# A change to a kernel

A Trainium2 kernel in raw Bass. Each change is traced through the code before it is run; then its result is given, and at the end why.

## The inputs

From the reference program:

~~~python
kernel_name = 'mk_macaron_d1_jaxref_r8_3975e0'
_drawn_inputs = setup_inputs
def setup_inputs(seed: int=0):
    np.random.seed(seed)
    _w = jnp.asarray
    def _L0_attn_setup():
        import jax, jax.numpy as jnp
        import numpy as np
        HEADS = 16
        KV_HEADS = 4
        DIM_HEAD = 128
        DIM = 256
        ROPE_BASE = 10000.0
        def rotate_half(t):
            t1, t2 = jnp.split(t, 2, axis=-1)
            return jnp.concatenate((-t2, t1), axis=-1)
        def apply_rotary(t, cos, sin):
            return t * cos + rotate_half(t) * sin
        key = jax.random.key(seed)
        ks = jax.random.split(key, 6)
        b, n = (4, 128)
        s = 1.0 / np.sqrt(DIM)
        x = jax.random.normal(ks[0], (b, n, DIM), dtype=jnp.float32)
        Wq = jax.random.normal(ks[1], (DIM, HEADS * DIM_HEAD), dtype=jnp.float32) * s
        Wk = jax.random.normal(ks[2], (DIM, KV_HEADS * DIM_HEAD), dtype=jnp.float32) * s
        Wv = jax.random.normal(ks[3], (DIM, KV_HEADS * DIM_HEAD), dtype=jnp.float32) * s
        Wo = jax.random.normal(ks[4], (HEADS * DIM_HEAD, DIM), dtype=jnp.float32) * s
        head_scale = 1.0 + 0.02 * jax.random.normal(ks[5], (1, HEADS, 1, 1), dtype=jnp.float32)
        return {'x': x, 'Wq': Wq, 'Wk': Wk, 'Wv': Wv, 'Wo': Wo, 'head_scale': head_scale}
    _L0_attn_in = _L0_attn_setup()
    def _L0_ffn_setup():
        import jax, jax.numpy as jnp
        import numpy as np
        D_MODEL = 256
        D_EXPERT = 1024
        EPS = 1e-08
        def ternary_quant(w):
            scale = jnp.mean(jnp.abs(w)) + EPS
            q = jnp.clip(jnp.round(w / scale), -1.0, 1.0) * scale
            return w + jax.lax.stop_gradient(q - w)
        key = jax.random.key(seed)
        k_x, k_up, k_gate, k_down = jax.random.split(key, 4)
        std_in = 1.0 / np.sqrt(D_MODEL)
        std_exp = 1.0 / np.sqrt(D_EXPERT)
        return {'x': jax.random.normal(k_x, (4, 256, D_MODEL), dtype=jnp.float32), 'W_up': jax.random.normal(k_up, (D_EXPERT, D_MODEL), dtype=jnp.float32) * std_in, 'W_gate': jax.random.normal(k_gate, (D_EXPERT, D_MODEL), dtype=jnp.float32) * std_in, 'W_down': jax.random.normal(k_down, (D_MODEL, D_EXPERT), dtype=jnp.float32) * std_exp}
    _L0_ffn_in = _L0_ffn_setup()
    _d = {'L0_attn_x': _L0_attn_in['x'], 'L0_attn_Wq': _L0_attn_in['Wq'], 'L0_attn_Wk': _L0_attn_in['Wk'], 'L0_attn_Wv': _L0_attn_in['Wv'], 'L0_attn_Wo': _L0_attn_in['Wo'], 'L0_attn_head_scale': _L0_attn_in['head_scale'], 'L0_ffn_W_up': _L0_ffn_in['W_up'], 'L0_ffn_W_gate': _L0_ffn_in['W_gate'], 'L0_ffn_W_down': _L0_ffn_in['W_down']}
    _x0 = _d['L0_attn_x']
    _d['L0_attn_x'] = jax.random.normal(jax.random.fold_in(jax.random.key(seed), 1), (16, 256, 256), dtype=_x0.dtype)
    del _x0
    return _d
def setup_inputs(seed=0):
    import zlib
    import numpy as np
    out = dict(_drawn_inputs(seed))
    spreads = {}
    factors = {}
    for name, (base, spread) in spreads.items():
        noise = np.random.default_rng([zlib.crc32(name.encode()), seed]).standard_normal(out[name].shape)
        drawn = base * np.exp(spread * noise) if base else spread * noise
        out[name] = jnp.asarray(drawn.astype(out[name].dtype))
    for name, factor in factors.items():
        out[name] = (out[name] * factor).astype(out[name].dtype)
    return out
~~~

## The kernel

This version passes the check below. Parts that the changes do not touch are left out, as marked.

~~~python
from contextlib import ExitStack
import numpy as np
import concourse.bass as bass
from concourse import mybir
F32 = mybir.dt.float32
F16 = mybir.dt.float16
ALU = mybir.AluOpType
ACT = mybir.ActivationFunctionType
AX = mybir.AxisListType
BATCH, SEQ, D = 16, 256, 256
HEADS, KV, DH = 16, 4, 128
E = 1024
TOK = BATCH * SEQ
P = 128
DC = D // P
FC = E // P
TILE = 512
TILES = TOK // TILE
SUB = TILE // P
# ... lines 20 to 30 left out
def program(nc, x, wq, wk, wv, wo, hscale, wu, wg, wd, cos_t, sin_t, out):
    ctx = ExitStack()
    with ctx:
        def sb(name, shape, dt):
            return ctx.enter_context(nc.sbuf_tensor(name, shape, dt))
        def pb(name):
            return ctx.enter_context(nc.psum_tensor(name, [P, 512], F32))
        def sem(name):
            return ctx.enter_context(nc.semaphore(name))
        X = sb("X", [P, TOK // P * D], F32)
# ... lines 41 to 51 left out
        ARENA = sb("ARENA", [P, 8192], F32)
        RQ, RO = ARENA[:, 0:4096], ARENA[:, 4096:8192]
        OH = ARENA[:, 0:2048].bitcast(F16)
        OL = ARENA[:, 2048:4096].bitcast(F16)
        XN7 = ARENA[:, 4096:5120].rearrange("p (t c s d) -> p t c s d", t=2, c=DC, s=2)
# ... lines 57 to 59 left out
        SCR = sb("SCR", [P, 9216], F32)
        RU, RG, RD = X[:, 4096:6144], X[:, 6144:8192], SCR[:, 4096:6144]
        RK, RV = SCR[:, 7168:8192], SCR[:, 8192:9216]
# ... lines 63 to 65 left out
        SG, H32 = pieces(0, 1024, F32, 2), pieces(1024, 2048, F32, 2)
        HH, HL = pieces(2048, 3072, F16, 4), pieces(3072, 4096, F16, 4)
        XN = SCR[:, 6144:7168].rearrange("p (t c s d) -> p t c s d", t=2, c=DC, s=2)
        M1, M2 = pieces(0, 1024, F32, 2), pieces(1024, 2048, F32, 2)
        QF, KF = pieces(3072, 4096, F32, 2), pieces(4096, 5120, F32, 2)
        VH, VL = (ARENA[:, lo:lo + 512].bitcast(F16).rearrange("p (g n) -> p g n", g=2) for lo in (6656, 7168))
        EX = SCR[:, 5632:7168].rearrange("p (b n) -> p b n", b=2)
        PR = ARENA[:, 5120:6656].bitcast(F16).rearrange("p (b n) -> p b n", b=2)
        PT = SCR[:, 7168:8704].bitcast(F16).rearrange("p (b k n) -> p b k n", b=2, k=12)
        XN2 = SCR[:, 8704:9216].rearrange("p (c s d) -> p c s d", c=DC, s=2)
        COS = sb("COS", [P, 256], F32)
        SIN = sb("SIN", [P, 256], F32)
        ST = sb("ST", [P, 4, 6], F32)
# ... lines 79 to 84 stand in the diff
        PSUMS = sb("PSUMS", [P, 4], F32)
        FSC = sb("FSC", [P, 4], F32)
        FHALF = sb("FHALF", [P, 4], F32)
        FNEG = sb("FNEG", [P, 4], F32)
# ... lines 89 to 93 left out
        PMAX = sb("PMAX", [P, 16], F32)
        PM4 = sb("PM4", [P, P], F32)
# ... lines 96 to 99 left out
        AFAC = sb("AFAC", [P, 4], F32)
# ... lines 101 to 105 left out
        RS = sb("RS", [P, 2, 4], F32)
# ... lines 107 to 112 left out
        xin = [sem(f"x_in{i}") for i in range(4)]
        ffn_raw = [sem(f"ffn_raw{i}") for i in range(3)]
        attn_raw, hs_in, tab_in = sem("attn_raw"), sem("hs_in"), sem("tab_in")
        consts = sem("consts_ready")
        neghalf = sem("neghalf_ready")
        ones = sem("ones_ready")
        f_part = [sem(f"f_partial{i}") for i in range(3)]
        tern = [sem(f"ternary_ready{i}") for i in range(3)]
        f_tot, f_sc, less = (sem(n) for n in ("f_total", "f_scales", "tern_cmp"))
        a_sc_dve = sem("a_scale_steps")
# ... lines 123 to 130 stand in the diff
                                            "down_done", "y_done", "x_done")} for l in range(2)]
        half_done, out_done = sem("last_sums_half_done"), sem("out_done")
        proj, swap, mul, add, v_hi, v_lo = (
            sem(n) for n in ("proj_done", "rope_swapped", "rope_mul", "rope_add", "v_hi", "v_lo"))
        s_done, mx, ex, rcp, pn = (
            sem(n) for n in ("scores_done", "max_done", "exp_done", "recip_done", "probs_normed"))
        pt_t = [sem(f"probs_turned{i}") for i in range(2)]
        p_hi, p_lo, o_done, oh, ol = (
            sem(n) for n in ("probs_hi", "probs_lo", "o_done", "o_hi", "o_lo"))
        w_done, x2, a_st, a_mv, a_ve, a_rs, a_xn, a_hi, a_lo, a_x = (
            sem("at_" + n) for n in ("wo_done", "x2", "stats", "meanvar", "vareps", "rstd", "xn", "hi", "lo", "turned"))
        xv = x.rearrange("b (t p) d -> p (b t) d", p=P)
        ov = out.rearrange("b (t p) d -> p (b t) d", p=P)
        XV = X[:, :].rearrange("p (j d) -> p j d", d=D)
        def wait(eng, s, value):
            if not isinstance(value, int) or value > 0:
                eng.wait_ge(s, value)
        def wait_alone(eng, s, value):
            if not isinstance(value, int):
                value = eng.to_reg(value)
                eng.wait_ge(consts, 5)
            eng.wait_ge(s, value)
        BLOCKS = ((0, 128), (128, 384))
        flat = lambda a: a[:, :, :].rearrange("p c n -> p (c n)")
# ... lines 155 to 163 stand in the diff
                cut = lambda a: a[:, :, q * 256:(q + 1) * 256]
                return cut(raw.rearrange("p (c e) -> p c e", c=DC)), cut(t)
# ... lines 166 to 181 stand in the diff
            return XXB[:, bass.ds(2 * n, 2), part * 512 + c * SEQ:part * 512 + (c + 1) * SEQ]
        def x_rows(b, part, c, lo=0, size=SEQ):
            return XX[:, bass.ds(b * 1024 + (part * 512 + c * SEQ + lo), size)]
        def batches(eng, body):
            body(0)
            body(1)
            with eng.Fori(2, BATCH) as b:
                body(b)
            body(BATCH)
        def for_tiles(eng, body):
            body(0)
            with eng.Fori(1, TILES) as n:
                body(n)
        block = ctx.enter_context(nc.Block())
        @block.sync
        def _(sp):
# ... lines 198 to 203 left out
            sp.dma_start(RK, wk.rearrange("(c p) e -> p c e", p=P)).then_inc(attn_raw, 16)
            sp.dma_start(RV, wv.rearrange("(c p) e -> p c e", p=P)).then_inc(attn_raw, 16)
            sp.dma_start(RQ, wq.rearrange("(c p) e -> p c e", p=P)).then_inc(attn_raw, 16)
            sp.dma_start(RO, wo.rearrange("(h p) d -> p h d", p=P)).then_inc(attn_raw, 16)
            def turn_norm(q, tile, turned):
                if isinstance(q, int):
                    sp.wait_ge(ln_lo, q)
                else:
                    ready = sp.to_reg(q)
                    sp.wait_ge(consts, 5)
                    sp.wait_ge(ln_lo, ready)
                sp.dma_start_transpose(XX[:, bass.ds(tile * 2048, 2048)].rearrange("p (k n) -> p k n", n=P),
                                       NHL[:, :, :, :].rearrange("p t m n -> p (t m n)")).then_inc(ln_x[turned], 16)
# ... lines 217 to 235 left out
            def batch(b):
                for i in range(PAIRS):
                    if real(b, i, 3):
                        e, par = PAIRS * b + i - 3, (i - 3) % 2
                        if isinstance(e, int):
                            sp.wait_ge(p_lo, e + 1)
                            wait(sp, o_done, e - 1)
# ... lines 243 to 254 left out
            with sp.Fori(0, TILES - 1) as n:
                sp.wait_ge(ff[1]["x_done"], n * SUB + SUB)
                sp.dma_start(ov[:, bass.ds(n * SUB, SUB), :], XV[:, bass.ds(n * SUB, SUB), :]).then_inc(out_done, 16)
            for half in range(2):
                j = TOK // P - SUB + 2 * half
                sp.wait_ge(ff[1]["x_done"], j + 2)
# ... lines 261 to 263 left out
        def _(gp):
            gp.memset(NEGHALF[:, :], -0.5).then_inc(neghalf, 1)
            gp.memset(PMAX[:, :], 0.0).then_inc(consts, 1)
            gp.memset(IDF[:, :], 0.0).then_inc(consts, 1)
            gp.memset(MASK[:, :], 0.0).then_inc(consts, 1)
            gp.wait_ge(consts, 3)
            gp.affine_select(out=IDF[:, :], in_=IDF[:, :], compare_op=ALU.not_equal, fill=1.0, base=0,
                             pattern=[[-1, P]], channel_multiplier=1).then_inc(consts, 1)
            gp.affine_select(out=MASK[:, P:2 * P], in_=MASK[:, P:2 * P], compare_op=ALU.is_ge, fill=MASKED, base=0,
                             pattern=[[-1, P]], channel_multiplier=1).then_inc(consts, 1)
            gp.memset(ONES[:, :], 1.0).then_inc(ones, 1)
            gp.memset(PM4[:, :], 0.0).then_inc(ones, 1)
            def rstd(q):
                wait(gp, ln_xn, 4 * q)
                wait_alone(gp, ln_mv, 4 * q + 4)
# ... lines 279 to 291 stand in the diff
            def rope_add(r, m, dst, scored):
                wait(gp, s_done, scored)
                gp.wait_ge(mul, r + 1)
                gp.tensor_tensor(dst, M1[:, m, :], M2[:, m, :], ALU.add).then_inc(add, 1)
            def rows_rstd(e):
                wait_alone(gp, a_mv, 2 * e + 2)
                gp.tensor_scalar(VE[:, 0:2], MV[:, 0:2, 1], 1.0 / LNS ** 2, EPS / LNS ** 2, ALU.mult, ALU.add).then_inc(a_ve, 1)
                gp.wait_ge(a_ve, e + 1)
                gp.tensor_tensor(RSTD[:, 0:2], VE[:, 0:2], NEGHALF[:, 0:2], ALU.pow).then_inc(a_rs, 1)
            def norm(e, par):
                wait_alone(gp, rcp, e + 1)
                for hh in range(2):
                    for blk, (lo, hi) in enumerate(BLOCKS):
                        c, lo, hi = 2 * hh + blk, 384 * hh + lo, 384 * hh + hi
                        last = gp.tensor_scalar(EX[:, par, lo:hi], EX[:, par, lo:hi], RI[:, par, c:c + 1], PS, ALU.mult, ALU.mult)
                last.then_inc(pn, 1)
            def batch(b):
                for i in range(PAIRS):
# ... lines 310 to 312 left out
                    if real(b, i, 0):
                        if k == 0:
                            if isinstance(b, int) and b + i == 0:
                                gp.wait_ge(ff[0]["down_done"], FC * TILES - 2)
                            rope_add(r - 1, 1 - m, KF[:, g, :], 8 * u - 8)
                        if isinstance(b, int) and b + i == 0:
                            gp.wait_ge(ff[0]["down_done"], FC * TILES)
# ... lines 320 to 322 left out
                    if i == 0 and ends(b) is not None:
                        rows_rstd(ends(b))
                    if isinstance(b, int) and (b, i) == (0, 1):
                        rstd(2 * TILES - 1)
# ... lines 327 to 339 stand in the diff
            act.dma_start(COS[:, :], cos_t).then_inc(tab_in, 16)
            act.dma_start(SIN[:, :], sin_t).then_inc(tab_in, 16)
            def first_hi():
# ... lines 343 to 384 stand in the diff
                act.copy(NHL2[:, 0, :], XN2.rearrange("p c s d -> p (c s d)")).then_inc(a_hi, 1)
            act.wait_ge(neghalf, 1)
            act.activation(WARM[:, 0:1], NEGHALF[:, 0:1], ACT.Silu)
            act.wait_ge(ffn_raw[0], 16)
            act.activation(flat(TU), RU, ACT.Abs, accum_out=PSUMS[:, 0:1]).then_inc(f_part[0], 1)
            first_hi()
# ... lines 391 to 401 stand in the diff
                    last = act.copy(M2[d:d + 64, m, :], PJ[m][s:s + 64, :])
                last.then_inc(swap, 1)
            def batch(b):
                for i in range(PAIRS):
                    g, k = divmod(i, 4)
                    u, t = 2 * b + g, PAIRS * b + i
                    if real(b, i, 0):
                        r, m = 5 * u + 1 + k, (5 * g + 1 + k) % 2
                        if k == 0:
                            act.wait_ge(proj, 6 * u + 1)
                            if isinstance(b, int) and b + i == 0:
                                act.wait_ge(ff[0]["hl_done"], FC * TILES - 1)
                            rope_swap(r - 1, 1 - m)
                        act.wait_ge(proj, 6 * u + 2 + k)
                        if isinstance(b, int) and b + i == 0:
                            act.wait_ge(ff[0]["hl_done"], FC * TILES)
# ... lines 418 to 420 left out
                    if real(b, i, 2):
                        e, par = t - 2, i % 2
                        wait(act, p_lo, e - 1)
                        for hh in range(2):
                            act.wait_ge(mx, 2 * e + hh + 1)
                            for blk, (lo, hi) in enumerate(BLOCKS):
                                c = 2 * hh + blk
                                last = act.activation(EX[:, par, 384 * hh + lo:384 * hh + hi], SBK[hh][:, lo:hi], ACT.Exp, bias=NM[:, par, c:c + 1],
                                                      scale=-1.0, accum_out=RS[:, par, c:c + 1])
                            last.then_inc(ex, 1)
                    if real(b, i, 3):
                        e, par = t - 3, (i - 3) % 2
                        act.wait_ge(pn, e + 1)
                        wait(act, pt_t[par], 16 * (4 * b + (i - 3) // 2))
                        act.copy(PR[:, par, 0:768], EX[:, par, :]).then_inc(p_hi, 1)
                    if k == 3 and real(b, i, 0):
                        act.wait_ge(proj, 6 * u + 6)
                        wait(act, o_done, 4 * u - 4)
                        act.mul(VH[:, g, :], RB[:, :], VS).then_inc(v_hi, 1)
                    if real(b, i, 5):
                        e = t - 5
                        act.wait_ge(o_done, e + 1)
                        h = 2 * ((i - 5) % PAIRS) * SEQ
                        act.mul(OH[:, h:h + 2 * SEQ], OB[(i - 5) % 2][:, :], 1.0 / PS).then_inc(oh, 1)
# ... lines 445 to 453 stand in the diff
                for s in range(SUB):
                    pe.wait_ge(ln_xn, s + 1)
                for c in range(DC):
                    for s in range(SUB):
                        last = pe.transpose(TB[c][:, s * P:(s + 1) * P], XN[:, s // 2, c, s % 2, :], IDF[:, :])
                    last.then_inc(ln_t0, 1)
            def keep_warm(times):
                for _ in range(times):
                    pe.matmul(GB[1][:, 0:P], IDF[:, :], IDF[:, :], start=True, stop=True)
            def total(i):
                if i == 0:
                    pe.wait_ge(ones, 1)
# ... lines 466 to 469 left out
            def largest():
                pe.wait_ge(ones, 2)
                pe.wait_ge(a_part, 11)
                pe.transpose(TB[0][:, 0:P], PM4[:, :], IDF[:, :]).then_inc(a_turn, 1)
            def largest_everywhere():
                pe.wait_ge(a_diag, 2)
                pe.matmul(AMAX, ONES[:, :], AMD[:, :], start=True, stop=True).then_inc(a_tot, 1)
            def up(layer, n, f):
# ... lines 478 to 482 left out
                wait(pe, s["silu_done"], j - 1)
# ... lines 484 to 492 left out
                wait(pe, s["h_done"], j - 1)
# ... lines 494 to 498 left out
            def down(layer, n, f):
# ... lines 500 to 502 left out
                if f == 0:
                    wait(pe, s["x_done"], SUB * n - SUB // 2 if not isinstance(n, int) or n > 0 else 0)
# ... lines 505 to 509 left out
                for sub in range(SUB):
                    if f == 0 and sub == SUB // 2:
                        wait(pe, s["x_done"], SUB * n)
# ... lines 513 to 518 left out
                last.then_inc(s["down_done"], 1)
            def pairs(dst, lh, ll, rh, rl, n, start, stop):
                todo = [(l, r, c) for l, r in ((lh, rh), (lh, rl), (ll, rh)) for c in range(n)]
                for x, (l, r, c) in enumerate(todo):
# ... lines 523 to 525 left out
            def project_qk(dst, wh, wl, h0, b):
                for hh in range(2):
                    w = slice((h0 + hh) * DH, (h0 + hh + 1) * DH)
                    last = pairs(dst[:, hh * SEQ:(hh + 1) * SEQ], lambda c: wh[:, c, w], lambda c: wl[:, c, w],
                                 lambda c: x_rows(b, 0, c), lambda c: x_rows(b, 1, c), DC, hh == 0, hh == 1)
                last.then_inc(proj, 1)
            def ffn(layer, n, prev):
                for f in range(FC):
# ... lines 534 to 541 stand in the diff
                        pe.wait_ge(ln_x[1], 16 * (TILES - 1))
                        project_qk(PJ[0], WKH, WKL, 0, 0)
                    if f >= LAG:
                        down(layer, n, f - LAG)
                    elif prev:
                        down(layer, n - 1, f + FC - LAG)
            pe.wait_ge(consts, 5)
            keep_warm(20)
            first_turn()
            total(0)
# ... lines 552 to 569 stand in the diff
                    last = pairs(dst[:, j * 256:(j + 1) * 256], lambda c: x_rows(b, 0, c, j * P, P), lambda c: x_rows(b, 1, c, j * P, P),
                                 lambda c: WVH[:, c, w], lambda c: WVL[:, c, w], DC, j == 0, j == 1)
                last.then_inc(proj, 1)
            def scores(t, i, u):
                pe.wait_ge(add, 5 * u + i % 4 + 2)
                g, kv = i // 4, i % 4 // 2
                for hh in range(2):
                    wait(pe, ex, 2 * t + hh - 1)
                    bk = SBK[hh]
                    for blk, (lo, hi) in enumerate(BLOCKS):
                        last = pe.matmul(bk[:, lo:hi], QF[:, i % 2, hh * SEQ + blk * P:hh * SEQ + (blk + 1) * P],
                                         KF[:, g, kv * SEQ:kv * SEQ + hi - lo], start=blk == 0, stop=blk == 1,
                                         skip_group_check=True)
                    last.then_inc(s_done, 1)
            def values(t, i, u, done):
                g, kv = i // 4, i % 4 // 2
                pe.wait_ge(v_lo, u + 1)
                wait(pe, ol, t - 1)
# ... lines 588 to 598 left out
            def output(b, i):
                pe.wait_ge(ol, PAIRS * (b - 1) + i + 1)
                if i == 0:
                    wait(pe, x2, 2 * (b - 1))
# ... lines 603 to 609 left out
            def batch(b):
                for i in range(PAIRS):
# ... lines 612 to 635 left out
                    if real(b, i, 0) and k == 3:
                        wait(pe, v_lo, u)
                        if isinstance(b, int) and b == 0:
                            pe.wait_ge(ln_x[0], 16 * (TILES - 1))
# ... lines 640 to 651 left out
        def _(ve):
            def stats(q, tile):
                for s in range(SUB):
                    ve.bn_stats(ST[:, s, :], X[:, bass.ds(tile * (SUB * D) + s * D, D)]).then_inc(ln_st, 1)
                for s in range(SUB):
                    wait_alone(ve, ln_st, 4 * q + s + 1)
                    ve.bn_aggr(MV[:, s, :], ST[:, s, :]).then_inc(ln_mv, 1)
            def center(q, tile, rows=XN):
                ve.wait_ge(ln_rs, q + 1)
                if isinstance(q, int) and q == 1:
                    ve.wait_ge(ln_t0, DC)
                else:
                    wait(ve, ln_lo, q - 1)
                for s in range(SUB):
                    ve.tensor_scalar(rows[:, s // 2, :, s % 2, :], X[:, bass.ds(tile * (SUB * D) + s * D, D)].rearrange("p (c d) -> p c d", c=DC),
                                     MV[:, s, 0:1], RSTD[:, s:s + 1], ALU.subtract, ALU.mult).then_inc(ln_xn, 1)
            def first_lo():
                for c in range(DC):
                    ve.wait_ge(ln_xh0, c + 1)
                    ve.tensor_tensor(x_tile(0, 1, c), TB[c][:, :].rearrange("p (t n) -> p t n", t=2), x_tile(0, 0, c),
                                     ALU.subtract).then_inc(ln_xl0, 1)
            def norm_lo(q, rows=XN):
                ve.wait_ge(ln_hi, q)
                ve.tensor_tensor(NHL[:, :, 1, :], rows.rearrange("p t c s d -> p t (c s d)"), NHL[:, :, 0, :],
                                 ALU.subtract).then_inc(ln_lo, 1)
            def residual(layer, tile):
                s = ff[layer]
                last = layer == 1 and isinstance(tile, int) and tile == TILES - 1
                if last:
                    ve.wait_ge(half_done, 1)
                else:
                    ve.wait_ge(s["down_done"], FC * tile + FC)
                for sub in range(SUB):
                    if last and sub == 2:
                        ve.wait_ge(s["down_done"], FC * TILES)
# ... lines 687 to 693 stand in the diff
                    ve.wait_ge(s["silu_done"], j + 1)
                    ve.wait_ge(s["g_done"], j + 1)
# ... lines 696 to 745 stand in the diff
                        ternary_scale(i)
                        ternary_piece(i, 0)
                        if i == 0:
                            first_lo()
                else:
                    for i, q in TERNARY[f]:
# ... lines 752 to 754 left out
            def ternary_piece(i, q):
                raw, t = quarter(i, q)
                ve.tensor_scalar(t, raw, FNEG[:, i:i + 1], None, ALU.is_lt).then_inc(less, 1)
                ve.wait_ge(less, ORDER.index((i, q)) + 1)
                ve.scalar_tensor_tensor(t, raw, FHALF[:, i:i + 1], t, ALU.is_gt, ALU.subtract).then_inc(tern[i], 1)
            def ternary_scale(i):
# ... lines 761 to 768 left out
                if i == 0:
                    ve.reciprocal(FREC[:, 0:1], FSC[:, 0:1]).then_inc(f_sc, 1)
                    ve.wait_ge(f_sc, 2)
                    ve.tensor_scalar(CS[:, :], FREC[:, 0:1], HSC, None, ALU.mult).then_inc(f_sc, 1)
                if i == 1:
                    ve.tensor_tensor(CY0[:, :], FSC[:, 0:1], FSC[:, 1:2], ALU.mult).then_inc(f_sc, 1)
                    ve.wait_ge(f_sc, 5)
                if i == 2:
                    ve.tensor_tensor(CY[:, :], CY0[:, :], FSC[:, 2:3], ALU.mult).then_inc(f_sc, 1)
                    ve.wait_ge(f_sc, 7)
            def diagonal():
                ve.wait_ge(a_turn, 1)
                ve.tensor_reduce(AMC[:, :], TB[0][:, 0:P], AX.X, ALU.max).then_inc(a_diag, 1)
                ve.wait_ge(a_diag, 1)
                ve.tensor_scalar(AMD[:, :], IDF[:, 0:4], AMC[:, 0:1], None, ALU.mult).then_inc(a_diag, 1)
            def scales():
                ve.wait_ge(a_tot, 1)
                ve.tensor_scalar(AMG[:, :], AMAX, WMIN, None, ALU.max).then_inc(a_sc_dve, 1)
                ve.wait_ge(a_sc_dve, 1)
                ve.reciprocal(AREC[:, :], AMG[:, :])
                ve.tensor_tensor(SCQ0[:, :], AMG[:, 0:1], AMG[:, 1:2], ALU.mult)
                ve.tensor_tensor(CW0[:, :], AMG[:, 2:3], AMG[:, 3:4], ALU.mult).then_inc(a_sc_dve, 1)
                ve.wait_ge(a_sc_dve, 2)
                ve.tensor_scalar(SCQ[:, :], SCQ0[:, :], -DH ** -0.5 / (WTOP * LNS * QS) ** 2, None, ALU.mult)
                ve.tensor_scalar(CW[:, :], CW0[:, :], 1.0 / (VS * WTOP * LNS * WTOP), None, ALU.mult)
                ve.tensor_scalar(AFAC[:, :], AREC[:, :], WTOP, None, ALU.mult).then_inc(a_sc, 1)
            ve.wait_ge(xin[0], 16)
            stats(0, 0)
            ve.wait_ge(consts, 5)
            center(0, 0)
            ternary(-1)
# ... lines 800 to 812 stand in the diff
                ve.wait_ge(swap, r + 1)
                two = lambda a: a.rearrange("p (h n) -> p h n", h=2)
                for dst, src, tb in ((M1[:, m, :], PJ[m][:, :], COS), (M2[:, m, :], M2[:, m, :], SIN)):
                    last = ve.tensor_tensor(two(dst), two(src), tb[:, :].unsqueeze(1).to_broadcast([P, 2, SEQ]), ALU.mult)
                last.then_inc(mul, 1)
            def batch(b):
                for i in range(PAIRS):
# ... lines 820 to 839 left out
                    if real(b, i, 6):
                        ve.wait_ge(oh, t - 5)
                        h = 2 * ((i - 6) % PAIRS) * SEQ
                        ve.scalar_tensor_tensor(OL[:, h:h + 2 * SEQ], OB[(i - 6) % 2][:, :], 1.0 / PS, OH[:, h:h + 2 * SEQ],
                                                ALU.mult, ALU.subtract).then_inc(ol, 1)
                    if real(b, i, 2):
                        ve.wait_ge(ex, 2 * e + 2)
                        wait(ve, pn, e - 1)
                        ve.reciprocal(RI[:, par, :], RS[:, par, :]).then_inc(rcp, 1)
                    if real(b, i, 3):
                        ve.wait_ge(p_hi, t - 2)
                        par = (i - 3) % 2
                        ve.tensor_tensor(PR[:, par, 768:1536], EX[:, par, :], PR[:, par, 0:768], ALU.subtract).then_inc(p_lo, 1)
                    if k == 3 and real(b, i, 0):
                        ve.wait_ge(v_hi, u + 1)
                        ve.scalar_tensor_tensor(VL[:, g, :], RB[:, :], VS, VH[:, g, :], ALU.mult, ALU.subtract).then_inc(v_lo, 1)
# ... lines 856 to 863 left out
                    if isinstance(b, int) and (b, i) == (0, 1):
                        ve.wait_ge(ff[0]["x_done"], SUB * TILES)
# ... lines 866 to 868 left out
            def rows_residual(e):
                ve.wait_ge(w_done, e + 1)
                for j in range(2):
                    rows = X[:, bass.ds(e * (2 * D) + j * D, D)]
                    ve.scalar_tensor_tensor(rows, WB[:, j * 256:(j + 1) * 256], CW[:, 0:1], rows, ALU.mult, ALU.add).then_inc(x2, 1)
            def rows_stats(e):
                for j in range(2):
                    wait_alone(ve, x2, 2 * e + j + 1)
                    ve.bn_stats(ST[:, j, :], X[:, bass.ds(e * (2 * D) + j * D, D)]).then_inc(a_st, 1)
                for j in range(2):
                    wait_alone(ve, a_st, 2 * e + j + 1)
                    ve.bn_aggr(MV[:, j, :], ST[:, j, :]).then_inc(a_mv, 1)
            def rows_center(e):
                ve.wait_ge(a_rs, e + 1)
                wait(ve, a_lo, e)
                for j in range(2):
                    ve.tensor_scalar(XN2[:, :, j, :], X[:, bass.ds(e * (2 * D) + j * D, D)].rearrange("p (c d) -> p c d", c=DC),
                                     MV[:, j, 0:1], RSTD[:, j:j + 1], ALU.subtract, ALU.mult).then_inc(a_xn, 1)
            def rows_lo(e):
                ve.wait_ge(a_hi, e + 1)
                ve.tensor_tensor(NHL2[:, 1, :], XN2.rearrange("p c s d -> p (c s d)"), NHL2[:, 0, :],
                                 ALU.subtract).then_inc(a_lo, 1)
            def last_rows(f):
                if f == 1:
                    rows_center(BATCH - 1)
                if f == 3:
                    rows_lo(BATCH - 1)
# ... lines 896 to 904 stand in the diff
    ang = (np.arange(SEQ, dtype=np.float32)[None, :] * inv[:, None]).astype(np.float32)
    c, s = np.cos(ang), np.sin(ang)
    c, s = np.float32(QS) * c.astype(np.float32), np.float32(QS) * s.astype(np.float32)
    return np.concatenate([c, c]), np.concatenate([-s, s])
def kernel(**inputs):
# ... lines 910 to 913 left out
    get = lambda n: np.asarray(inputs[n])
    data = {
        "x": get("L0_attn_x"), "wq": get("L0_attn_Wq"), "wk": get("L0_attn_Wk"), "wv": get("L0_attn_Wv"),
        "wo": get("L0_attn_Wo"), "hscale": np.broadcast_to(get("L0_attn_head_scale").reshape(1, HEADS), (P, HEADS)),
# ... lines 918 to 921 left out
    for name, a in data.items():
        arrays["in_" + name] = np.ascontiguousarray(a)
        args.append(nc.dram_tensor("in_" + name, a.shape, mybir.dt.from_np(a.dtype), kind="ExternalInput").ap())
    args.append(nc.dram_tensor("out", (BATCH, SEQ, D), F32, kind="ExternalOutput").ap())
    program(nc, *args)
    return run(nc, [arrays], core_ids=[0]).results[0]["out"]
~~~

## The check

Each version is built for the chip and then run in the instruction-level simulator with its race detector on. The run must end, and the outputs must be finite and agree with the reference within bounds. A version can fail by a data race, a semaphore race, a deadlock, NaN or inf, wrong values, a read of memory that it has not written, or a refusal by the build. The simulator fills memory that was never written with NaN and refuses most reads of bytes that still belong to an earlier tile. The race detector takes semaphore waits and drains, with what follows from them, as order. Queue order serves between TensorE's matmuls and transposes, except in the row-tile case below; on another engine it does not order a compute instruction's write after an earlier compute instruction's read, whatever the distance. It also counts as data races, when nothing orders them, two engines on one PSUM bank and 32-partition quadrant, reads included; two matmuls from different row tiles of one tiling mode into one bank and quadrant; and two Pool instructions in which different Q7 cores both read or both write the same 16 partitions, the cores being counted from each operand's start partition. A wait on an engine's compute instruction covers its earlier compute instructions. Most reads of SBUF or PSUM bytes last written under another tensor's name are refused, padding included.

## Change 1, to the kernel above

~~~diff
--- before.py
+++ after.py
@@ -79,6 +79,7 @@
         MV = sb("MV", [P, 4, 2], F32)
         VE = sb("VE", [P, 4], F32)
         RSTD = sb("RSTD", [P, 4], F32)
+        NB = sb("NB", [P, 4], F32)
         NEGHALF = sb("NEGHALF", [P, 4], F32)
         WARM = sb("WARM", [P, 2], F32)
         HS = sb("HS", [P, HEADS], F32)
@@ -123,8 +124,8 @@
         hs_mul, a_part, a_tot, a_sc = sem("wo_head_scaled"), sem("a_partial"), sem("a_total"), sem("a_scales")
         a_turn, a_diag = sem("a_partial_turned"), sem("a_diagonal")
         w_hi, w_ready = sem("w_hi"), sem("attn_weights_ready")
-        ln_st, ln_mv, ln_ve, ln_rs, ln_xn, ln_hi, ln_lo = (
-            sem("ln_" + n) for n in ("stats", "meanvar", "vareps", "rstd", "xn", "hi", "lo"))
+        ln_st, ln_mv, ln_ve, ln_rs, ln_nb, ln_xn, ln_hi, ln_lo = (
+            sem("ln_" + n) for n in ("stats", "meanvar", "vareps", "rstd", "bias", "xn", "hi", "lo"))
         ln_x = [sem(f"ln_turned{i}") for i in range(2)]
         ln_t0, ln_xh0, ln_xl0 = (sem("ln_first_" + n) for n in ("turned", "xh", "xl"))
         ff = [{n: sem(f"{n}_{l}") for n in ("u_done", "g_done", "silu_done", "h_done", "hh_done", "hl_done",
@@ -155,9 +156,11 @@
         CUTS = [(RQ, WQH, WQL, 1024, 0), (RK, WKH, WKL, 256, 1), (RV, WVH, WVL, 256, 2), (RO, WOH, WOL, 1024, 3)]
         CUT0 = 4
         LAG = 3
-        TERNARY = {-1: [(0, 0), (1, 0)], 0: [(0, 1), (1, 1)], 1: [(0, 2), (2, 0)], 2: [(1, 2)], 3: [(0, 3), (2, 1)],
-                   4: [(1, 3)], 5: [(2, 2)], 6: [(2, 3)]}
+        TERNARY = {-1: [(0, 0), (1, 0)], 0: [(0, 1), (1, 1), (0, 2)], 1: [(2, 0)], 2: [(2, 1), (1, 2)], 4: [(0, 3), (1, 3)],
+                   5: [(2, 2)], 7: [(2, 3)]}
         ORDER = [q for f in TERNARY for q in TERNARY[f]]
+        MAXIMA = {9: [(1, 0)], 13: [(0, 1)], 15: [(0, 0)], 18: [(2, 0), (3, 0)], 20: [(0, 2)], 21: [(3, 3)], 22: [(0, 3), (3, 1)],
+                  29: [(3, 2)]}
         def quarter(i, q):
             raw, t = ((RU, TU), (RG, TG), (RD, TD))[i]
             if i < 2:
@@ -166,16 +169,21 @@
             return raw[:, q * 512:(q + 1) * 512], flat(t)[:, q * 512:(q + 1) * 512]
         def real(b, i, lag):
             return not isinstance(b, int) or 0 <= PAIRS * b + i - lag < STEPS
-        def ln_jobs(n):
-            if isinstance(n, int) and n == 0:
-                return [(-1, 1, 2, 3, 1, 1)]
-            if isinstance(n, int) and n == TILES - 1:
-                return [(3, 4, 4, 5, 2 * n, n - 1)]
-            return [(3, 4, 4, 5, 2 * n, n + 1), (6, 7, 7, FC, 2 * n + 1, n - 1)]
-        def turned_ahead(n, f0):
-            if isinstance(n, int) and n == 0:
-                return 0, 0
-            return (1, n) if f0 == 3 else (0, n)
+        NORMS = {}
+        def norm_job(q, tile, stats, bias, center, hi, lo):
+            for work, piece in (("stats", stats), ("bias", bias), ("center", center), ("hi", hi), ("lo", lo)):
+                NORMS.setdefault((work, piece), []).append((q, tile))
+        norm_job(1, 1, -1, 1, 2, 3, 3)
+        for n in range(1, TILES):
+            at = FC * n
+            if n < TILES - 1:
+                norm_job(2 * n, n + 1, at, at + 2, at + 3, at + 3, at + 3)
+            norm_job(2 * n + 1 if n < TILES - 1 else 2 * n, n - 1, at + 4, at + 6, at + 7, at + 9, at + 9)
+        LAST_NORM = 2 * TILES - 2
+        def norms(work, n, f):
+            return NORMS.get((work, FC * n + f), ())
+        def turned_ahead(q):
+            return (q + 1) % 2, q // 2
         def ends(b):
             return None if isinstance(b, int) and not 0 <= b - 2 < BATCH else b - 2
         def x_tile(n, part, c):
@@ -279,13 +287,13 @@
                 gp.tensor_scalar(VE[:, :], MV[:, :, 1], 1.0 / LNS ** 2, EPS / LNS ** 2, ALU.mult, ALU.add).then_inc(ln_ve, 1)
                 gp.wait_ge(ln_ve, q + 1)
                 gp.tensor_tensor(RSTD[:, :], VE[:, :], NEGHALF[:, :], ALU.pow).then_inc(ln_rs, 1)
-            def ffn(layer, n, jobs):
+            def ffn(layer, n):
                 s = ff[layer]
                 for f in range(FC):
                     gp.wait_ge(s["hh_done"], FC * n + f + 1)
                     gp.tensor_tensor(HL[:, f % 4, :], H32[:, f % 2, :], HH[:, f % 4, :], ALU.subtract).then_inc(s["hl_done"], 1)
-                    for f0, _, _, _, q, _ in jobs:
-                        if f == f0:
+                    if layer == 0:
+                        for q, _ in norms("stats", n, f):
                             rstd(q)
                     if layer == 1 and isinstance(n, int) and n == 0 and f == 0:
                         rows_rstd(BATCH - 1)
@@ -327,13 +335,10 @@
             gp.wait_ge(neghalf, 1)
             rstd(0)
             rstd(1)
-            for n in range(CUT0):
-                ffn(0, n, ln_jobs(n))
-            with gp.Fori(CUT0, TILES - 1) as n:
-                ffn(0, n, ln_jobs(n))
-            ffn(0, TILES - 1, ln_jobs(TILES - 1))
+            for n in range(TILES):
+                ffn(0, n)
             batches(gp, batch)
-            for_tiles(gp, lambda n: ffn(1, n, []))
+            for_tiles(gp, lambda n: ffn(1, n))
         @block.scalar
         def _(act):
             act.dma_start(HS[:, :], hscale).then_inc(hs_in, 16)
@@ -343,42 +348,61 @@
                 for c in range(DC):
                     act.wait_ge(ln_t0, c + 1)
                     act.copy(x_tile(0, 0, c), TB[c][:, :].rearrange("p (t n) -> p t n", t=2)).then_inc(ln_xh0, 1)
+            def norm_center(q, tile):
+                act.wait_ge(ln_nb, q)
+                if q == 1:
+                    act.wait_ge(ln_t0, DC)
+                else:
+                    act.wait_ge(ln_lo, q - 1)
+                for s in range(SUB):
+                    act.activation(XN[:, s // 2, :, s % 2, :], X[:, tile * (SUB * D) + s * D:tile * (SUB * D) + (s + 1) * D].rearrange("p (c d) -> p c d", c=DC),
+                                   ACT.Identity, bias=NB[:, s:s + 1], scale=RSTD[:, s:s + 1]).then_inc(ln_xn, 1)
             def norm_hi(q, turned, times, rows=XN):
                 act.wait_ge(ln_xn, 4 * q + 4)
                 wait(act, ln_x[turned], 16 * times)
                 act.copy(NHL[:, :, 0, :], rows.rearrange("p t c s d -> p t (c s d)")).then_inc(ln_hi, 1)
-            def ffn(layer, n, jobs):
+            def high(layer, n, f):
+                s = ff[layer]
+                j = FC * n + f
+                act.wait_ge(s["h_done"], j + 1)
+                wait(act, s["down_done"], j - 3)
+                act.copy(HH[:, f % 4, :], H32[:, f % 2, :]).then_inc(s["hh_done"], 1)
+            def ffn(layer, n):
                 s = ff[layer]
                 for f in range(FC):
                     j = FC * n + f
                     act.wait_ge(s["u_done"], j + 1)
                     wait(act, s["h_done"], j - 1)
                     act.activation(SG[:, f % 2, :], UB[f % 2][:, :], ACT.Silu, scale=SU16[:, 0:1]).then_inc(s["silu_done"], 1)
-                    if layer == 0 and isinstance(n, int) and n + f == 0:
+                    if layer == 0 and n + f == 0:
                         act.wait_ge(ffn_raw[2], 16)
                         act.activation(flat(TD), RD, ACT.Abs, accum_out=PSUMS[:, 2:3]).then_inc(f_part[2], 1)
-                    act.wait_ge(s["h_done"], j + 1)
-                    wait(act, s["down_done"], j - 3)
-                    act.copy(HH[:, f % 4, :], H32[:, f % 2, :]).then_inc(s["hh_done"], 1)
-                    for f0, _, fh, _, q, tile in jobs:
-                        if f == fh:
-                            norm_hi(q, *turned_ahead(n, f0))
+                    if f > 0:
+                        high(layer, n, f - 1)
+                    elif not isinstance(n, int) or n > 0:
+                        high(layer, n - 1, FC - 1)
                     if layer == 0:
+                        for q, tile in norms("center", n, f):
+                            norm_center(q, tile)
+                        for q, tile in norms("hi", n, f):
+                            norm_hi(q, *turned_ahead(q))
                         weights(n, f)
                     if layer == 1 and isinstance(n, int) and n == 0 and f == 3:
                         rows_hi(BATCH - 1)
             def weights(n, f):
-                if isinstance(n, int) and n == 1:
-                    if f == 0:
+                h = FC * n + f - 10
+                if 0 <= h < HEADS // 2:
+                    if h == 0:
                         act.wait_ge(hs_in, 16)
                         act.wait_ge(attn_raw, 64)
-                    for h in range(2 * f, 2 * f + 2):
+                    for h in range(2 * h, 2 * h + 2):
                         act.mul(RO[:, h * D:(h + 1) * D], RO[:, h * D:(h + 1) * D], HS[:, h:h + 1]).then_inc(hs_mul, 1)
-                if (not isinstance(n, int) or n >= CUT0) and f in (0, 2, 3, 4):
-                    act.wait_ge(a_sc, 1)
-                    raw, hi, _, size, c = CUTS[(0, 2, 3, 4).index(f)]
-                    cols = bass.ds((n - CUT0) * size, size)
-                    act.mul(flat(hi)[:, cols], raw[:, cols], AFAC[:, c:c + 1]).then_inc(w_hi, 1)
+                for i, piece in enumerate((2, 2, 5, 6)):
+                    if n >= CUT0 and f == piece:
+                        act.wait_ge(a_sc, 1)
+                        raw, hi, _, size, c = CUTS[i]
+                        cols = slice((n - CUT0) * size, (n - CUT0 + 1) * size)
+                        act.mul(flat(hi)[:, cols], raw[:, cols], AFAC[:, c:c + 1]).then_inc(w_hi, 1)
             def rows_hi(e):
                 act.wait_ge(a_xn, 2 * e + 2)
                 wait(act, a_x, 16 * e)
@@ -391,11 +415,9 @@
             act.wait_ge(ffn_raw[1], 16)
             act.activation(flat(TG), RG, ACT.Abs, accum_out=PSUMS[:, 1:2]).then_inc(f_part[1], 1)
             act.wait_ge(f_sc, 1)
-            for n in range(CUT0):
-                ffn(0, n, ln_jobs(n))
-            with act.Fori(CUT0, TILES - 1) as n:
-                ffn(0, n, ln_jobs(n))
-            ffn(0, TILES - 1, ln_jobs(TILES - 1))
+            for n in range(TILES):
+                ffn(0, n)
+            high(0, TILES - 1, FC - 1)
             def rope_swap(r, m):
                 wait(act, add, r - 1)
                 for d, s in ((0, 64), (64, 0)):
@@ -445,9 +467,10 @@
                     if i == 2 and ends(b) is not None:
                         rows_hi(ends(b))
                     if isinstance(b, int) and (b, i) == (0, 3):
-                        norm_hi(2 * TILES - 1, 0, TILES - 1, XN7)
+                        norm_hi(2 * TILES - 1, *turned_ahead(2 * TILES - 1), XN7)
             batches(act, batch)
-            for_tiles(act, lambda n: ffn(1, n, []))
+            for_tiles(act, lambda n: ffn(1, n))
+            high(1, TILES - 1, FC - 1)
         @block.tensor
         def _(pe):
             def first_turn():
@@ -534,8 +557,10 @@
                     up(layer, n, f)
                     if layer == 0 and isinstance(n, int) and n + f == 0:
                         total(2)
-                    if layer == 0 and isinstance(n, int) and (n, f) == (CUT0 - 1, FC - 1):
+                    if layer == 0 and (n, f) == (CUT0 - 1, FC - 1):
                         largest()
+                    if layer == 0 and (n, f) == (CUT0, 0):
+                        largest_everywhere()
                     if layer == 0 and isinstance(n, int) and (n, f) == (TILES - 1, FC - 1):
                         pe.wait_ge(w_ready, 4 * len(CUTS))
                         pe.wait_ge(ff[0]["silu_done"], FC * TILES - 1)
@@ -552,18 +577,12 @@
             keep_warm(8)
             total(1)
             ffn(0, 0, False)
-            for n in range(1, CUT0):
+            for n in range(1, TILES):
                 if n == 1:
                     pe.wait_ge(ln_x[1], 16)
                 else:
                     pe.wait_ge(ln_x[0], 16 * (n - 1))
                 ffn(0, n, True)
-            largest_everywhere()
-            with pe.Fori(CUT0, TILES - 1) as n:
-                pe.wait_ge(ln_x[0], 16 * n - 16)
-                ffn(0, n, True)
-            pe.wait_ge(ln_x[0], 16 * (TILES - 2))
-            ffn(0, TILES - 1, True)
             def project_v(dst, b, g):
                 for j in range(2):
                     w = slice(g * 256, g * 256 + 256)
@@ -687,7 +706,10 @@
                     rows = X[:, bass.ds(tile * (SUB * D) + sub * D, D)]
                     ve.scalar_tensor_tensor(rows, YB[sub // 2][:, (sub % 2) * D:(sub % 2 + 1) * D], CY[:, 0:1], rows,
                                             ALU.mult, ALU.add).then_inc(s["x_done"], 1)
-            def ffn(layer, n, jobs, prev):
+            def norm_bias(q):
+                ve.wait_ge(ln_rs, q + 1)
+                ve.scalar_tensor_tensor(NB[:, :], MV[:, :, 0], -1.0, RSTD[:, :], ALU.mult, ALU.mult).then_inc(ln_nb, 1)
+            def ffn(layer, n, prev):
                 s = ff[layer]
                 for f in range(FC):
                     j = FC * n + f
@@ -696,50 +718,46 @@
                     wait(ve, s["hl_done"], j - 1)
                     ve.scalar_tensor_tensor(H32[:, f % 2, :], SG[:, f % 2, :], CS[:, 0:1], GB[f % 2][:, :],
                                             ALU.mult, ALU.mult).then_inc(s["h_done"], 1)
-                    if layer == 0 and isinstance(n, int) and n == 0 and f in TERNARY:
+                    if layer == 0 and n == 0 and f in TERNARY:
                         ternary(f)
                     if layer == 1 and isinstance(n, int) and n == 0:
                         last_rows(f)
-                    if layer == 0 and f == 0 and (not isinstance(n, int) or n > 1):
-                        norm_lo(2 * n - 1)
+                    if layer == 0:
+                        for q, _ in norms("lo", n, f):
+                            norm_lo(q)
                     if f == LAG - 1 and prev:
                         residual(layer, n - 1)
-                    for f0, fc, _, fl, q, tile in jobs:
-                        if f == f0:
-                            if f0 == 6 or isinstance(n, int) and n == TILES - 1:
-                                wait_alone(ve, s["x_done"], SUB * n)
+                    if layer == 0:
+                        for q, tile in norms("stats", n, f):
+                            if tile < n:
+                                ve.wait_ge(s["x_done"], SUB * tile + SUB)
                             stats(q, tile)
-                        if f == fc:
-                            center(q, tile)
-                        if f == fl:
-                            norm_lo(q)
-                    if layer == 0:
+                        for q, _ in norms("bias", n, f):
+                            norm_bias(q)
                         weights(n, f)
             def weights(n, f):
-                if isinstance(n, int):
-                    maxima = {(1, 0): [(1, 0)], (1, 1): [(2, 0)], (1, 4): [(0, 1)], (1, 5): [(0, 0)], (2, 1): [(0, 2), (0, 3)], (2, 5): [(3, 0)],
-                              (3, 1): [(3, 1), (3, 2)], (3, 5): [(3, 3)]}
-                    for w, piece in maxima.get((n, f), ()):
-                        ve.wait_ge(attn_raw, 64)
-                        if w == 3:
-                            ve.wait_ge(hs_mul, 4 * piece + 4)
-                        ve.tensor_reduce(PMAX[:, 4 * piece + w:4 * piece + w + 1], (RQ, RK, RV, RO)[w][:, piece * 1024:(piece + 1) * 1024],
-                                         AX.X, ALU.max, apply_absolute_value=True).then_inc(a_part, 1)
-                    if (n, f) == (CUT0 - 1, 5):
-                        ve.wait_ge(a_part, 10)
-                        ve.wait_ge(ones, 2)
-                        ve.tensor_reduce(PM4[:, 0:4], PMAX[:, :].rearrange("p (j w) -> p w j", w=4), AX.X, ALU.max).then_inc(a_part, 1)
-                    if (n, f) == (CUT0 - 1, 6):
-                        diagonal()
-                    if (n, f) == (CUT0 - 1, 7):
-                        scales()
-                if (not isinstance(n, int) or n >= CUT0) and f in (1, 3, 4, 5):
-                    i = (1, 3, 4, 5).index(f)
-                    raw, hi, lo, size, c = CUTS[i]
-                    cols = bass.ds((n - CUT0) * size, size)
-                    ve.wait_ge(w_hi, (n - CUT0) * len(CUTS) + i + 1)
-                    ve.scalar_tensor_tensor(flat(lo)[:, cols], raw[:, cols], AFAC[:, c:c + 1],
-                                            flat(hi)[:, cols], ALU.mult, ALU.subtract).then_inc(w_ready, 1)
+                piece = FC * n + f
+                for w, part in MAXIMA.get(piece, ()):
+                    ve.wait_ge(attn_raw, 64)
+                    if w == 3:
+                        ve.wait_ge(hs_mul, 4 * part + 4)
+                    ve.tensor_reduce(PMAX[:, 4 * part + w:4 * part + w + 1], (RQ, RK, RV, RO)[w][:, part * 1024:(part + 1) * 1024],
+                                     AX.X, ALU.max, apply_absolute_value=True).then_inc(a_part, 1)
+                if piece == max(MAXIMA):
+                    ve.wait_ge(a_part, 10)
+                    ve.wait_ge(ones, 2)
+                    ve.tensor_reduce(PM4[:, 0:4], PMAX[:, :].rearrange("p (j w) -> p w j", w=4), AX.X, ALU.max).then_inc(a_part, 1)
+                if (n, f) == (CUT0 - 1, FC - 1):
+                    diagonal()
+                if (n, f) == (CUT0, 0):
+                    scales()
+                for i, at in enumerate((2, 5, 6, 7)):
+                    if n >= CUT0 and f == at:
+                        raw, hi, lo, size, c = CUTS[i]
+                        cols = slice((n - CUT0) * size, (n - CUT0 + 1) * size)
+                        ve.wait_ge(w_hi, (n - CUT0) * len(CUTS) + i + 1)
+                        ve.scalar_tensor_tensor(flat(lo)[:, cols], raw[:, cols], AFAC[:, c:c + 1],
+                                                flat(hi)[:, cols], ALU.mult, ALU.subtract).then_inc(w_ready, 1)
             def ternary(f):
                 if f == -1:
                     for i in range(2):
@@ -800,13 +818,10 @@
             ve.wait_ge(xin[1], 16)
             ve.wait_ge(ln_rs, 1)
             stats(1, 1)
-            for n in range(CUT0):
+            for n in range(TILES):
                 if 0 < n < 3:
                     ve.wait_ge(xin[n + 1], 16)
-                ffn(0, n, ln_jobs(n), n > 0)
-            with ve.Fori(CUT0, TILES - 1) as n:
-                ffn(0, n, ln_jobs(n), True)
-            ffn(0, TILES - 1, ln_jobs(TILES - 1), True)
+                ffn(0, n, n > 0)
             ve.wait_ge(tab_in, 32)
             def rope_mul(r, m):
                 wait(ve, add, r - 1)
@@ -896,9 +911,9 @@
             batches(ve, batch)
             rows_residual(BATCH - 1)
             rows_stats(BATCH - 1)
-            ffn(1, 0, [], False)
+            ffn(1, 0, False)
             with ve.Fori(1, TILES) as n:
-                ffn(1, n, [], True)
+                ffn(1, n, True)
             residual(1, TILES - 1)
 def rotary_tables():
     inv = (1.0 / np.float32(10000.0) ** (np.arange(0, DH, 2, dtype=np.float32) / np.float32(DH))).astype(np.float32)
~~~

### Trace

1. Hunks, in order.
- `NB` [P,4] added, and semaphore `ln_nb`.
- `TERNARY` is re-timed; `MAXIMA` is added; `ln_jobs` is replaced by `NORMS`/`norm_job`/`norms`; `turned_ahead(q)` is rewritten; `LAST_NORM` is defined.
- Pool: `rstd(q)` follows the "stats" schedule, and the loop is unrolled.
- ACT: `norm_center` writes XN from X, RSTD and NB and increments `ln_xn`; the HH copy becomes `high`, one piece late; norms and weights are driven by piece number.
- PE: `largest_everywhere` moves into (CUT0, 0), and loops are unrolled.
- DVE: `norm_bias` writes NB; `norm_lo`, stats, maxima, `diagonal`, `scales` and cuts are re-timed.

2. NB. `norm_bias(q)` reads MV and RSTD after `ve.wait_ge(ln_rs, q + 1)` and writes all of NB[:, 0:4]. ACT reads NB after `act.wait_ge(ln_nb, q)`. The first call is q=1, giving `ln_nb`=1, so the numbering agrees. Can norm_bias(q+1) overwrite NB while ACT still reads it? It waits for `ln_rs` q+2, and `rstd(q+1)` first waits `ln_xn` at 4(q+1), which is every center of q. That wait also protects RSTD. `Identity` with [P,1] fp32 bias and scale from SBUF is a legal ScalarE form: the Trainium skill's ScalarE page allows per-partition pointer operands for both.

3. MV. Does stats(q+1) overwrite MV under norm_bias(q), on the same DVE queue? `bn_aggr` waits on `ln_st` from the new `bn_stats`, which follow norm_bias(q) in the queue; a wait on an engine's compute instruction covers its earlier compute instructions. Pool's read of MV ended before `ln_rs`. ST is protected too, since norm_bias(q) waited through `ln_rs` on all the aggregations.

4. `ln_xn` now has two incrementing engines. DVE gives 4 for q=0. ACT starts q=1 after `ln_nb`=1, hence after `rstd(1)`, which waited `ln_xn`≥4. For q=15 a DVE center would wait for `ln_rs` 16, behind `ln_xn` 60. The increments never mix.

5. H32/HH with the late copy. At j=8 ACT issues Silu(8), then `high(0, 0, 7)`. DVE's h(8) waits `hl_done` 7, so H32 slot 0 was read at j=6. HL(6) needs HH(6), copied in ACT step 7 before Silu(8). There is no cycle. The last copy is `high(0, TILES - 1, FC - 1)` after the loop, and layer 1 has its own. All 64 copies are issued.

6. TERNARY and MAXIMA. `ORDER` still lists 12 pieces. (0,2) comes at f=0 and (1,2) at f=2, ahead of f=4; (0,3) and (1,3) come at 4, ahead of f=6; (2,3) at 7, ahead of down(6) at step 9. MAXIMA has 10 entries, so `a_part` 10 then 11 fit. Head scaling runs at pieces 10 to 17: `hs_mul` reaches 16 before (3,3) at 21. `largest` at PE step 31 follows DVE piece 29; `diagonal` runs at 31; `largest_everywhere` at 32; `scales` at DVE 32 and the first cut at 34. These can proceed.

7. Norm schedule by hand, TILES=8, FC=8.
- q=1: bias 1, center 2, hi and lo 3.
- n=1, at=8: q=2, stats 8, bias 10, center, hi and lo 11; q=3 on tile 0, stats 12, bias 14, center 15, hi and lo 17.
- n=4, at=32: q=8, stats 32, center, hi and lo 35; q=9, stats 36, bias 38, center 39, hi and lo 41.
- n=6, at=48: q=13, center 55, hi and lo 57.
- n=7, at=56: only the second call runs, with q=2n=14 and tile 6: stats 60, bias 62, center 63, hi 65, lo 65.

For q=3, `rstd(4)` at piece 16 waits `ln_xn` 16, given at piece 15, and tile 0 has `x_done` 4 at piece 10, before 12. XN is protected by `act.wait_ge(ln_lo, q - 1)`.

8. Are hi 65 and lo 65 ever looked up? `norms(work, n, f)` uses key FC*n+f, called only for layer 0 with n in 0..7 and f in 0..7. The largest key is 63. Layer 1 is shut out by `if layer == 0`. After the loop ACT issues only `high(0, 7, 7)`. `LAST_NORM`, 14, is defined, but no added line uses it, and unchanged lines cannot name it. The removed schedule ran this norm inside the loop: `[(3, 4, 4, 5, 2 * n, n - 1)]` gave hi at f=4 and lo at f=5 of n=7, so the left-out lines had no need of a second copy. So `norm_hi(14)` and `norm_lo(14)` are never issued.

9. Consequence in counts. `norm_lo` runs for q=1..13, one increment each: `ln_lo`=13. SP's `turn_norm` for q=14 waits `ln_lo`≥14. `turned_ahead` shows the parity: norm_hi(2) waits `ln_x[1]`≥16 for turn 1, norm_hi(3) waits `ln_x[0]`≥16 for turn 2. Even turns go to `ln_x[0]`, and q=2..12 are six turns, 96.

10. Who needs more? In ACT batch 0, i=3, `norm_hi(2 * TILES - 1, *turned_ahead(2 * TILES - 1), XN7)` takes (0, 7) and waits `ln_x[0]`≥112. PE, at b=0 and k=3, waits `ln_x[0], 16 * (TILES - 1)`=112. A DVE `center(15)` would wait `ln_lo`≥14, and `norm_lo(15)` would wait `ln_hi`≥15. Could q=15 supply the missing increment? ACT cannot pass 112 before the turn of q=14, which needs `ln_lo` 14, and DVE's next `norm_lo` needs `ln_hi` above the 13 reached. The circle has no entry.

11. Can the run reach that point? PE at (7, 7) waits `ln_x[1]`≥112, from q=1,3,...,13: seven turns, all issued. `w_ready` 16: cuts run at n=4..7, four each, 16. So layer 0 ends and batch 0 begins.

12. Weighing: the buffer and semaphore orders checked in steps 2 to 6 hold on the printed lines. The missing hi and lo of norm 14 are certain on every schedule: ACT and PE stop on `ln_x[0]` at 96 of 112, and SP on `ln_lo` at 13 of 14. The forecast is a hang.

Verdict before the run: it deadlocks (chance of passing: 3 in 100).

### Result

The version deadlocked.

~~~text
DeadlockException: Deadlock detected!
simulate(): machine quiescent with 68 timeline(s) still parked — deadlock:
  core 0 I-101: parked on SemWait { wait: SyncWait { sync_type: semaphore, id: 138, ant_name: Some("ln_lo"), wait_mode: sem_ge_imm, wait_value: Some(14), wait_reg: None }, receive_overhead_ns: 0 }
  core 0 I-1460: parked on SemWait { wait: SyncWait { sync_type: semaphore, id: 171, ant_name: Some("max_done"), wait_mode: sem_ge_imm, wait_value: Some(3), wait_reg: None }, receive_overhead_ns: 8 }
  core 0 I-3540: parked on SemWait { wait: SyncWait { sync_type: semaphore, id: 139, ant_name: Some("ln_turned0"), wait_mode: sem_ge_imm, wait_value: Some(112), wait_reg: None }, receive_overhead_ns: 29 }
[cut]
~~~

## Trying a fix

Steps 8 to 10 found it: keys 65 of norm 14 are never looked up, so `ln_lo` stops below 14 and `ln_turned0` below 112. But ACT parks earlier than step 12 says, on `max_done` 3 in `batch`. Both calls belong after the layer 0 loops.

~~~diff
--- before.py
+++ after.py
@@ -419,4 +419,5 @@
                 ffn(0, n)
             high(0, TILES - 1, FC - 1)
+            norm_hi(LAST_NORM, *turned_ahead(LAST_NORM))
             def rope_swap(r, m):
                 wait(act, add, r - 1)
@@ -823,4 +824,5 @@
                     ve.wait_ge(xin[n + 1], 16)
                 ffn(0, n, n > 0)
+            norm_lo(LAST_NORM)
             ve.wait_ge(tab_in, 32)
             def rope_mul(r, m):
~~~

`norm_hi(14)` waits for `ln_xn` 60 and `ln_x[1]` 112, both supplied; `norm_lo(14)` then brings `ln_lo` to 14, and its turn brings `ln_x[0]` to 112. `EX` overlaps `XN`, but the first exp waits for `mx` from DVE instructions behind `norm_lo(14)`, which itself followed `norm_hi(14)`. The remaining risk is a second fault in attention or layer 1, which this run never finished; the printed late copies there count correctly. Chance of passing: 86 in 100.

The patched version passed the check.

The run confirms that the two missing pieces of norm 14 were the whole fault the check met; the patched version was not run on a chip. The patch cures it and keeps the new schedule. The entries at 65 stay in `NORMS`, unused. That `mx` comes from DVE behind `norm_lo(14)` is likely, a guess at left-out lines.

## Why change 1 failed

What decides the case is that an entry of `NORMS` runs only if a loop looks up its key. `norms` asks for `FC * n + f` in layer 0 alone, so nothing past 63 is fetched; this comes from the code. Before the change the loop itself held these stages. A chip would hang too: the Trainium skill's page on debugging hangs lists unsatisfiable semaphore waits as a cause.

The trace in hindsight. The forecast of a deadlock was right, and steps 7 to 9 decided it. Step 12 is false in "ACT and PE stop on `ln_x[0]` at 96 of 112", for ACT: in the printed order at b=0, i=3, the exp of e=1 waits for `mx` to reach 2*1+0+1=3 before `norm_hi(2 * TILES - 1, *turned_ahead(2 * TILES - 1), XN7)`. The message shows that value parked, without naming the engine, so ACT likely never reached that norm.

Step 10's DVE `center(15)` rests on left-out lines. The result confirms step 11's arrival in batch 0, and the patched version's pass bears out that steps 2 to 6 hid no second fault that the check finds.

To carry over. When work moves from per-loop job lists into a table keyed by a global piece number, compute the keys of every stage for the first and the last iteration and compare them with the keys that the loops look up. A key outside that range needs a call of its own, as `stats(1, 1)` gives the stats entry at -1, or a piece number inside the range; where there is neither, recount the semaphores that the lost stage increments.
